# A change to a kernel

A Trainium2 kernel in raw Bass. Each change is traced through the code before it is run; then its result is given, and at the end why.

## The inputs

From the reference program:

~~~python
kernel_name = 'mk_adaln_ffn_d1_seqx_r4_30d875'
~~~

The reference program's inputs, by name, type and shape:

~~~text
x: float32 [2, 1024, 256]
cond_1024: float32 [2, 256]
L0_cond_weight: float32 [256, 256]
L0_ffn_router_w: float32 [8, 256]
L0_ffn_router_b: float32 [8]
L0_ffn_lang_w: float32 [4, 256]
L0_ffn_lang_b: float32 [4]
L0_ffn_w1: float32 [8, 256, 1024]
L0_ffn_b1: float32 [8, 1024]
L0_ffn_w2: float32 [8, 1024, 256]
L0_ffn_b2: float32 [8, 256]
~~~

## The kernel

This version passes the check below. Parts that the changes do not touch are left out, as marked.

~~~python
from contextlib import ExitStack
import concourse.bass as bass
from concourse import mybir
F32, F16 = mybir.dt.float32, mybir.dt.float16
F8 = mybir.dt.float8e4
BF16 = mybir.dt.bfloat16
I16, I32, U32 = mybir.dt.int16, mybir.dt.int32, mybir.dt.uint32
ALU, ACT, AX = mybir.AluOpType, mybir.ActivationFunctionType, mybir.AxisListType
ON_PE, ON_DVE = mybir.EngineType.PE, mybir.EngineType.DVE
RED = bass.bass_isa.ReduceOp
P = 128
NB, SEQ, D = 2, 1024, 256
E, L, F = 8, 4, 1024
NR = E + L
N = NB * SEQ
T = N // P
TB = T // NB
K = 2
NT = N * K // P + E - 1
WIDE = range(E, NT)
KD, KF = D // P, F // P
GH = KF // 2
ROW = D + E
ROW16 = 2 * ROW
EPS = 1e-8
HALF = KD * F
SLOTS = 4
RING = 3
OUTS = 5
ROWS = 5
WARM = 10
AHEAD = 2
DIRECT = 3
PLACE = (0, 4, 3, 8, 2, 3, 7, 9, 6, 5, 2, 1, 0, 5, 1, 2)
SPLIT_ORDER = (0, 2, 4, 6, 9, 8, 3, 7, 11, 1, 10, 12, 13, 14, 15, 5)
HIGHS = {0: (0, 2, 4, 6, 9), 1: (8, 3), 2: (7,), 3: (11,), 5: (1, 10), 7: (12,), 9: (13,), 11: (14,), 13: (15,), 15: (5,)}
LOWS = {1: (4,), 2: (6, 9, 8, 3), 3: (7,), 4: (11,), 5: (1, 10), 7: (12,), 9: (13,), 11: (14,), 13: (15,), 15: (5,)}
GROUPS = ((0, 2, 4), (6, 8, 11), (1, 9), (3, 7), (10, 12), (5, 13), (14, 15))
GRAM_BANKS = (7, 5, 6, 7, 5, 7, 5)
EARLY_GROUPS = 3
GRAMS = {4: 4, 7: 5, 9: 6}
XACT = 5
TURNED = 7
CURS = 5
BANKS_Y = 5
WIDTH_Y = D + NR
XCHUNKS = (0, 2, 4, 8, 12, 16)
BATCH = 8
NH = 2 * RING
BIG = 1e30
MAGIC = 1.5 * float(1 << 23)
FIELD_SCALE = 268 - 64
FIELD_GELU = 27
FIELD_MAX = 254
ULP = float(1 << 23)
ROUND = 1.5 * ULP
FIELD_H = 389 - 127
FIELD_HB = 267
FIELD_O = 113 + 64
C_GELU, C_H, C_O, C_P, NCUR = KF, KF + 1, KF + 2, KF + 3, KF + 4
def adaln_moe(nc, x, cond, cw, rw, rb, lw, lb, w1, b1, w2, b2, out):
    y_rows = nc.dram_tensor("y_rows", (N + P, ROW), F32, kind="Internal").ap()
# ... lines 63 to 67 left out
    with ctx:
        def sb(name, shape, dt=F32):
            return ctx.enter_context(nc.sbuf_tensor(name, shape, dt))
        def sem(name):
            return ctx.enter_context(nc.semaphore(name))
        wsp = sb("wsp", [P, E, 4 * HALF], F16)
# ... lines 74 to 83 left out
        def carve(n):
            at[0] += n
            assert at[0] <= 2 * HALF
            return scratch[:, at[0] - n:at[0]]
        W = carve(KD * D).rearrange("p (k d) -> p k d", k=KD)
        WT = carve(KD * D).rearrange("p (o i) -> p o i", o=KD)
# ... lines 90 to 100 left out
        iota = wsp[:, 4, 0:P * K * T].bitcast(I16).rearrange("p (s c) -> p s c", c=K * T)
        tilehot = wsp[:, 4, P * K * T:(P + NT) * K * T].rearrange("p (n c) -> p n c", c=K * T)
# ... lines 103 to 106 left out
        before = sb("before", [P, E, E])
        tok1 = sb("tok1", [P, K * T], I32)
        tok16 = sb("tok16", [P, K * T], F16)
        padi = sb("padi", [P, 1], I32)
        padf = sb("padf", [P, 1])
# ... lines 112 to 115 left out
        RL = rows[0:NR, 1, 0:D]
        biasr = sb("biasr", [P, NR])
        R = sb("R", [P, KD, NR])
# ... lines 119 to 149 left out
        slot = sb("slot", [P, 3, K * T], I16)
        idx = sb("idx", [P, NT], U32)
        warm = sb("warm", [P, 1])
        work = wsp[:, 4, (P + NT) * K * T:].bitcast(F32)
        route_at = [0]
        def share(*shape):
            n = 1
            for q in shape:
                n *= q
            route_at[0] += n
            assert route_at[0] <= 2 * HALF - (P + NT) * K * T // 2
            flat = work[:, route_at[0] - n:route_at[0]]
            return flat.rearrange("p (t e) -> p t e", t=shape[0]) if len(shape) == 2 else flat.rearrange(
                "p (k t e) -> p k t e", k=shape[0], t=shape[1])
        lg, lpp, le = share(T, NR), share(T, L + 1), share(T, L)
        tiles_i = share(NT - E, E)[0:1].bitcast(I32)
        padv = share(1, NT)[:, 0, :]
        eq, r2, oh = share(T, E), share(T, E), share(K, T, E)
        pex = payv[:, :, D:ROW]
        own = share(K, T, E)
        cmp = own[0:1].rearrange("p k t e -> p (k t e)")[:, 0:(NT - E) * E].rearrange("p (n e) -> p n e", e=E)
        h32 = pay[:, 0:2 * GH * P].rearrange("p (g n) -> p g n", g=2)
        hsp = pay[:, 2 * GH * P:2 * GH * P + NH * GH * P].bitcast(F16).rearrange(
            "p (h s c n) -> p h s c n", h=NH, s=2, c=GH)
        hraw = pay[:, 2 * GH * P:2 * GH * P + NH * GH * P].rearrange("p (h c n) -> p h c n", h=NH, c=GH)
        ohv = onehot[:, :].rearrange("p (s c) -> p s c", s=P)
        xwords = onehot[:, 0:RING * 2 * D].bitcast(F32).rearrange("p (r n) -> p r n", r=RING)
        xsp = onehot[:, 0:RING * 2 * D].rearrange("p (r s k n) -> p r s k n", r=RING, s=2, k=KD)
        outb = onehot[:, RING * 2 * D:(RING + OUTS) * 2 * D].bitcast(F32).rearrange("p (r n) -> p r n", r=OUTS)
        ps = ctx.enter_context(nc.psum_tensor("ps", [P, 8, 512], F32))
        HB, OB, XB, MB, SB, LB, RB = 0, 3, 6, 4, 5, 4, 2
        YMAX, YS, BM, BS, WS = 0, 128, 192, 384, 400
        ones_ready = sem("ones_ready"); ident_set = sem("ident_set"); ident_ready = sem("ident_ready")
        warm_ready = sem("warm_ready"); zero_ready = sem("zero_ready")
        consts = sem("consts"); iota_ready = sem("iota_ready"); consts2 = sem("consts2")
        cond_in = sem("cond_in"); cw_in = sem("cw_in"); rl_in = sem("rl_in"); b1_in = sem("b1_in"); bias_in = sem("bias_in")
        x_in = [sem(f"x_in{c}") for c in range(len(XCHUNKS) - 1)]
        w_in = [sem(f"w_in{i}") for i in range(max(PLACE) + 1)]
        b2_in = sem("b2_in"); pads_out = sem("pads_out"); x_copied = sem("x_copied"); y_written = sem("y_written")
        p_written = sem("p_written")
        cond_psum = sem("cond_psum"); wt_psum = sem("wt_psum"); wt_ready = sem("wt_ready"); rl_psum = sem("rl_psum")
        sq_ready = sem("sq_ready"); v_psum = sem("v_psum"); v_ready = sem("v_ready"); v_root = sem("v_root")
        d_ready = sem("d_ready"); rd_ready = sem("rd_ready"); d_psum = sem("d_psum"); wr_psum = sem("wr_psum")
# ... lines 193 to 197 left out
        p_exp = sem("p_exp"); p_sum = sem("p_sum"); p_inv = sem("p_inv"); picked = sem("picked"); p_ready = sem("p_ready"); counted = sem("counted"); ranked = sem("ranked")
        tile_hot = sem("tile_hot"); tok_hot = sem("tok_hot"); hot_ready = sem("hot_ready"); mapped = sem("mapped"); idx_ready = sem("idx_ready")
        te_ready = sem("te_ready")
        w_sq = sem("w_sq"); w_max = sem("w_max"); w_raw = sem("w_raw"); w_rounded = sem("w_rounded")
        gram_done, w_psum, w_scaled, w_t = (
            [sem(f"{name}{g}") for g in range(len(GROUPS))] for name in ("gram_done", "w_psum", "w_scaled", "w_t"))
        w_high = sem("w_high"); w_split = sem("w_split")
# ... lines 205 to 211 left out
        def parts_of(n):
            e = n // 2
            if n % 2 == 0:
                return [wsp[:, e, s * HALF:(s + 1) * HALF].rearrange("p (c d) -> p c d", d=D) for s in range(2)]
            both = wsp[:, e, 2 * HALF:4 * HALF].rearrange("p (c s d) -> p c s d", c=KF, s=2)
            return [both[:, :, s, :] for s in range(2)]
        def earlier(n):
            return [m for m in range(n) if PLACE[m] == PLACE[n]]
        def staged_flat(n):
            q = PLACE[n]
            if q < 4:
                return stage[:, q, :]
            e = (E - 1, 5, E - 2)[(q - 4) // 2]
            return wsp[:, e, q % 2 * 2 * HALF:(q % 2 + 1) * 2 * HALF].bitcast(F32)
        def staged(n):
            return staged_flat(n).rearrange("p (c d) -> p c d", d=D)
        def wait_split(eng, n):
            eng.wait_ge(w_split, SPLIT_ORDER.index(n) + 1)
        def group_of(n):
            return [n in halves for halves in GROUPS].index(True)
        def column(n):
            return [m for halves in GROUPS for m in halves].index(n)
        def of_group(ap, g):
            n = column(GROUPS[g][0])
            return ap[:, n:n + len(GROUPS[g])]
        def times_turned(j):
            return len([i for i in range(TURNED, j + 1) if i % RING == j % RING])
        def wait_turned(eng, j):
            if j < TURNED:
                eng.wait_ge(t_done, j + 1)
            else:
                eng.wait_ge(turned[j % RING], 16 * times_turned(j))
        def experts_of(engine, j, n):
            _, values = nc.values_load_multi_w_load_instructions(
                te[0:1, bass.ds(j, n)], engines=(engine,), min_val=0, max_val=E - 1,
                skip_runtime_bounds_check_because="te counts experts and is cut off at the last one")
            return values
        def lookup(engine):
            known = {}
            def expert(j):
                if j < E:
                    return j
                if j not in known:
                    n = min(BATCH, NT - j)
                    known.update(zip(range(j, j + n), experts_of(engine, j, n)))
                return known[j]
            return expert
        block = ctx.enter_context(nc.Block())
        @block.sync
        def _(sp):
# ... lines 262 to 265 left out
            sp.dma_start(b1r[:, :], b1.rearrange("e (c p) -> (e c) p", p=P)).then_inc(b1_in, 16)
            sp.dma_start(biasr[:, 0:E], rb.rearrange("(a n) -> a n", a=1).broadcast_to([P, E])).then_inc(bias_in, 16)
            sp.dma_start(biasr[:, E:NR], lb.rearrange("(a n) -> a n", a=1).broadcast_to([P, L])).then_inc(bias_in, 16)
            def load_weights(n):
                for m in earlier(n):
                    wait_split(sp, m)
                src = (w1_v if n % 2 == 0 else w2_v)[n // 2]
                dst = staged(n).rearrange("p (k a) d -> p k (a d)", k=KD if n % 2 == 0 else KF)
                sp.dma_start(dst, src).then_inc(w_in[PLACE[n]], 16)
            for n in (0, 4, 2, 11, 8, 6):
# ... lines 276 to 292 left out
            sp.dma_start(b2bc[:, :, :].rearrange("p e d -> p (e d)"),
                         b2.rearrange("(a e) d -> a (e d)", a=1).broadcast_to([P, E * D])).then_inc(b2_in, 16)
            for j in range(RING):
                sp.wait_ge(gathered[j], 16)
# ... lines 297 to 311 left out
        def _(pool):
# ... lines 313 to 315 left out
            g.memset(ident[:, :], 0.0).then_inc(ident_set, 1)
            pool.wait_ge(ident_set, 1)
            g.affine_select(out=ident[:, :], in_=ident[:, :], compare_op=ALU.not_equal, fill=1.0, base=0,
                            pattern=[[-1, P]], channel_multiplier=1).then_inc(ident_ready, 1)
            g.memset(tri[:, :], 1.0).then_inc(consts, 1)
            g.memset(ones32[:, :], 1.0).then_inc(consts, 1)
            g.iota(first[:, :], pattern=[[-1, E]], base=E, channel_multiplier=0).then_inc(consts, 1)
            g.iota(eids[:, :], pattern=[[1, E]], base=0, channel_multiplier=0).then_inc(consts, 1)
            g.iota(over_base[:, :], pattern=[[-P, E]], base=(E - 1) * P, channel_multiplier=0).then_inc(consts, 1)
            g.memset(before[:, :, :], float(P)).then_inc(consts, 1)
            g.iota(tok1[:, :], pattern=[[0, K], [SEQ, NB], [1, TB]], base=1, channel_multiplier=TB).then_inc(consts, 1)
            g.iota(padi[:, :], pattern=[[0, 1]], base=N + 1, channel_multiplier=1).then_inc(consts, 1)
            g.iota(tiles_i[:, :, :], pattern=[[P, NT - E], [0, E]], base=0, channel_multiplier=0).then_inc(consts, 1)
            g.iota(te[:, 0:E], pattern=[[1, E]], base=0, channel_multiplier=0).then_inc(consts, 1)
            g.memset(lpp[:, :, L:L + 1], 0.0).then_inc(consts, 1)
            g.memset(rows[:, 0, :], 0.0).then_inc(zero_ready, 1)
            pool.wait_ge(consts, 11)
            g.affine_select(out=tri[:, :], in_=tri[:, :], compare_op=ALU.is_gt, fill=0.0, base=0,
                            pattern=[[1, P]], channel_multiplier=-1).then_inc(consts2, 1)
            g.affine_select(out=before[:, :, :], in_=before[:, :, :], compare_op=ALU.is_gt, fill=0.0, base=0,
                            pattern=[[1, E], [-1, E]], channel_multiplier=0).then_inc(consts2, 1)
            g.tensor_copy(ident16[:, :], ident[:, :]).then_inc(consts2, 1)
            g.tensor_copy(padf[:, :], padi[:, :]).then_inc(consts2, 1)
            g.tensor_copy(tok16[:, :], tok1[:, :]).then_inc(consts2, 1)
            g.tensor_copy(homes[:, :], eids[:, :]).then_inc(consts2, 1)
            g.iota(iota[:, :, :], pattern=[[1, P], [0, K * T]], base=0, channel_multiplier=0).then_inc(iota_ready, 1)
            def over(ap, n):
                return ap.rearrange("p (t a) -> p t a", a=1).broadcast_to([P, T, n])
            pool.wait_ge(best, 1)
            g.tensor_tensor(pex, lg[:, :, 0:E], over(s1[:, 3, :], E), ALU.subtract).then_inc(p_in, 1)
            def scale_early(g_):
                pool.wait_ge(w_raw, g_ + 1)
                g.tensor_scalar(of_group(wround, g_), of_group(wraw, g_).bitcast(I32), 2.0 ** -24, ROUND, ALU.mult,
                                ALU.add).then_inc(w_rounded, 1)
                pool.wait_ge(w_rounded, g_ + 1)
                g.tensor_scalar(of_group(wscale, g_).bitcast(I32), of_group(wround, g_), -ULP,
                                (FIELD_SCALE + 1 + ROUND) * ULP, ALU.mult, ALU.add).then_inc(w_scaled[g_], 1)
                for n in GROUPS[g_]:
                    c = column(n)
                    last = g.tensor_scalar(wt[:, n:n + 1], wround[:, c:c + 1], -(ROUND + 1), 1.0, ALU.add, ALU.mult)
                last.then_inc(w_t[g_], 1)
            scale_early(0)
            pool.wait_ge(second, 1)
            g.tensor_tensor(pe1[:, 0, :], s1[:, 4, :], s1[:, 3, :], ALU.subtract).then_inc(p_in, 1)
            pool.wait_ge(p_exp, 2)
            g.tensor_scalar(pe1[:, 2, :], pe1[:, 1, :], 1.0, None, ALU.add).then_inc(p_sum, 1)
            pool.wait_ge(p_inv, 1)
            g.tensor_tensor(pex, pex, over(pe1[:, 1, :], E), ALU.mult).then_inc(p_ready, 1)
            pool.wait_ge(p_ready, 1)
            for b in range(NB):
                g.dma_start(y_tiles[:, b, :, D:ROW], payv[:, b * TB:(b + 1) * TB, D:ROW]).then_inc(p_written, 16)
            scale_early(1)
            scale_early(2)
            def gather(j):
                g.indirect_dma_start(out=rows[:, j % ROWS, :], out_offset=None, in_=y_rows,
                                     in_offset=bass.IndirectOffsetOnAxis(ap=idx[:, j:j + 1], axis=0)
                                     ).then_inc(gathered[j % ROWS], 16)
            pool.wait_ge(y_written, 16 * 4)
            pool.wait_ge(p_written, 16 * NB)
            pool.wait_ge(pads_out, 32)
            pool.wait_ge(idx_ready, 1)
            def gather_next(j):
                wait_turned(pool, j - ROWS)
                pool.wait_ge(cur_ready, j - ROWS + 1)
                gather(j)
            for j in range(ROWS):
                gather(j)
            for j in range(ROWS, ROWS + AHEAD):
                gather_next(j)
            for j in range(NT):
                if j + ROWS + AHEAD < NT:
                    gather_next(j + ROWS + AHEAD)
                if j < NT - 3:
                    pool.wait_ge(o_read, j + 1)
                    g.tensor_scalar(outb[:, j % OUTS, :], outb[:, j % OUTS, :], cur[:, j % CURS, C_P:NCUR], None,
                                    ALU.mult).then_inc(o_ready, 1)
                    pool.wait_ge(o_ready, j + 1)
                else:
                    pool.wait_ge(o_last, j - NT + 4)
                if j == 0:
                    pool.wait_ge(x_copied, 16 * NB)
                else:
                    pool.wait_ge(added, 16 * j)
                g.indirect_dma_start(out=out, out_offset=bass.IndirectOffsetOnAxis(ap=idx[:, j:j + 1], axis=0),
                                     in_=outb[:, j % OUTS, :], in_offset=None,
                                     compute_op=ALU.add).then_inc(added, 16)
            pool.wait_ge(added, 16 * NT)
        @block.tensor
        def _(pe):
            mm, tr = nc.tensor.matmul, nc.tensor.transpose
            def keep_warm(n, bank, width):
                for _ in range(n):
                    mm(ps[:, bank, 512 - width:512], ones[:, :], ones[:, 0:1].broadcast_to([P, width]), start=True, stop=True)
            pe.wait_ge(ones_ready, 1)
            keep_warm(8, 5, 256)
# ... lines 411 to 429 left out
            def transpose_x(q):
                if 2 * q in XCHUNKS:
                    pe.wait_ge(x_in[XCHUNKS.index(2 * q)], 16)
                if q >= 2:
                    pe.wait_ge(xt_ready, q - 1)
                for t in range(2):
                    for k in range(KD):
                        last = tr(ps[:, 6 + q % 2, (t * KD + k) * P:(t * KD + k + 1) * P],
                                  xin[:, 2 * q + t, k * P:(k + 1) * P], ident[:, :])
                last.then_inc(xt_psum, 1)
# ... lines 440 to 442 left out
            for b in range(NB):
                for o in range(KD):
                    last = mm(ps[:, 3, b * D + o * P:b * D + (o + 1) * P],
                              dcol[:, o, b:b + 1].broadcast_to([P, P]), ident[:, :], start=True, stop=True)
            last.then_inc(d_psum, 1)
            transpose_x(2)
            pe.wait_ge(rd_ready, 1)
            pe.wait_ge(wt_ready, 1)
            for k in range(KD):
                for o in range(KD):
                    last = mm(ps[:, LB, k * NB * NR:(k + 1) * NB * NR], WT[:, o, k * P:(k + 1) * P],
                              Rd[:, o, :, :].rearrange("p b n -> p (b n)"), start=(o == 0), stop=(o == KD - 1))
            last.then_inc(wr_psum, 1)
            transpose_x(3)
            def rows_of_y(t):
                pe.wait_ge(xt_ready, t // 2 + 1)
                if t >= BANKS_Y:
                    pe.wait_ge(lg_read, t - BANKS_Y + 1)
                for k in range(KD):
                    last = mm(ps[:, t % BANKS_Y, 0:WIDTH_Y], xT[:, t, k * P:(k + 1) * P], Wyr[:, t // TB, k, :],
                              start=(k == 0), stop=(k == KD - 1))
                last.then_inc(y_psum, 1)
            def gram(g):
                for h in range(g):
                    if GRAM_BANKS[h] == GRAM_BANKS[g]:
                        if h < EARLY_GROUPS:
                            pe.wait_ge(w_raw, h + 1)
                        else:
                            pe.wait_ge(w_scaled[h], 1)
                if GRAM_BANKS[g] == SB:
                    pe.wait_ge(nfb_ready, 1)
                for i, n in enumerate(GROUPS[g]):
                    pe.wait_ge(w_in[PLACE[n]], 16 * (len(earlier(n)) + 1))
                    half = staged_flat(n).bitcast(BF16).rearrange("p (a two) -> p a two", two=2)
                    for c in range(HALF // P):
                        cols = half[:, c * P:(c + 1) * P, 1]
                        last = mm(ps[:, GRAM_BANKS[g], i * P:(i + 1) * P], cols, cols, start=(c == 0),
                                  stop=(c == HALF // P - 1))
                last.then_inc(gram_done[g], 1)
            def sum_squares(g):
                if g < EARLY_GROUPS:
                    pe.wait_ge(w_sq, sum(len(h) for h in GROUPS[0:g + 1]))
                else:
                    pe.wait_ge(w_max, g - EARLY_GROUPS + 1)
                mm(ps[:, GRAM_BANKS[g], WS:WS + len(GROUPS[g])], ones32[:, :], of_group(wsum, g), start=True,
                   stop=True).then_inc(w_psum[g], 1)
            pe.wait_ge(consts, 11)
            pe.wait_ge(consts2, 6)
            pe.wait_ge(wyr_ready, 1)
            for t in range(T):
                rows_of_y(t)
                if t == 1:
                    pe.wait_ge(b1_in, 16)
                    tr(ps[:, SB, BM:BM + E * KF], b1r[:, :], ident[0:E * KF, 0:E * KF]).then_inc(b1_psum, 1)
                    transpose_x(4)
                if t == 3:
                    transpose_x(5)
                    pe.wait_ge(ym_ready, 1)
                    tr(ps[0:1, SB, YMAX:YMAX + P], ysm[:, :], ident[:, :]).then_inc(ym_psum, 1)
                if t == 4:
                    pe.wait_ge(y_max, 1)
                    mm(ps[:, SB, YS:YS + 1], ones32[0:1, :], ymax[0:1, 1:2], start=True, stop=True).then_inc(ys_psum, 1)
                    transpose_x(6)
                    transpose_x(7)
                    pe.wait_ge(b1_ready, 1)
                    pe.wait_ge(ys_ready, 1)
                    tr(ps[0:E, SB, 256:256 + P], bmx[:, :], ident[:, :]).then_inc(bm_psum, 1)
                if t == 7:
                    pe.wait_ge(b1_max, 1)
                    mm(ps[:, SB, BS:BS + E], bm8[:, 0:1].broadcast_to([E, P]), ident[0:E, 0:E], start=True,
                       stop=True).then_inc(bs_psum, 1)
            gram(0)
# ... lines 515 to 518 left out
            pe.wait_ge(picked, 1)
            mm(ps[:, 3, 0:E], ones[:, :], Mt[:, :], start=True, stop=True).then_inc(counted, 1)
            for h in range(2):
                place = ps[:, RB, h * T * E:(h + 1) * T * E]
                mm(place, tri[:, :], M16[:, :, :].rearrange("p t e -> p (t e)"), start=True, stop=False)
                if h:
                    mm(place.rearrange("p (t e) -> p t e", e=E), ones[:, :],
                       homes[:, :].rearrange("p (a e) -> p a e", a=1).broadcast_to([P, T, E]), start=False, stop=False)
                for t in range(T - 1):
                    last = mm(place[:, (t + 1) * E:T * E].rearrange("p (a e) -> p a e", e=E), ones[:, :],
                              M16[:, t:t + 1, :].broadcast_to([P, T - 1 - t, E]), start=False, stop=(t == T - 2))
            last.then_inc(ranked, 1)
            sum_squares(1)
            gram(2)
            keep_warm(4, 1, 512)
            sum_squares(2)
            pe.wait_ge(tok_hot, 1)
            for q in range(4):
                pe.wait_ge(hot_ready, q + 1)
                for c in range(q * K * T // 4, (q + 1) * K * T // 4):
                    last = mm(ps[:, MB, 0:NT], ohv[:, :, c], tilehot[:, :, c], start=(c == 0), stop=(c == K * T - 1))
            last.then_inc(mapped, 1)
            gram(3)
            keep_warm(WARM, 1, 512)
            expert = lookup(ON_PE)
            def transpose_rows(j):
                pe.wait_ge(gathered[j % ROWS], 16 * (j // ROWS + 1))
                if j:
                    pe.wait_ge(x_split, j)
                row = rows[:, j % ROWS, 0:D].bitcast(F16)
                to = ps[:, XB, 0:D].bitcast(F16)
                for q in range(2 * KD):
                    last = tr(to[:, q * P:(q + 1) * P], row[:, q * P:(q + 1) * P], ident16[:, :])
                last.then_inc(t_done, 1)
            def up_step(j, g, c):
                e = expert(j)
                steps = [(0, 0, 0), (0, 0, 1), (0, 1, 0), (0, 1, 1), (1, 0, 0), (1, 1, 0)]
                for q, (w, k, part) in enumerate(steps):
                    o = w * HALF + k * F + (g * GH + c) * P
                    last = mm(ps[:, HB + (2 * j + g) % RING, c * P:(c + 1) * P],
                              wsp[:, bass.ds(e, 1), o:o + P].rearrange("p a f -> p (a f)"),
                              xsp[:, j % RING, part, k, :], start=(q == 0), stop=(q == len(steps) - 1))
                return last
            def down_step(j, g, c):
                e = expert(j)
                cc = g * GH + c
                if j < DIRECT:
                    return mm(ps[:, OB + j % 2, 0:D], hraw[:, (2 * j + g) % NH, c, :], staged(2 * j + 1)[:, cc, :],
                              start=(cc == 0), stop=(cc == KF - 1))
                o = 2 * HALF + cc * 2 * D
                if j not in WIDE:
                    steps = ((0, 0, D), (0, D, D), (1, 0, D))
                else:
                    steps = ((0, 0, 2 * D), (1, 0, D))
                for q, (part, w, width) in enumerate(steps):
                    last = mm(ps[:, OB + j % 2, 0:width], hsp[:, (2 * j + g) % NH, part, c, :],
                              wsp[:, bass.ds(e, 1), o + w:o + w + width].rearrange("p a f -> p (a f)"),
                              start=(cc == 0 and q == 0), stop=(cc == KF - 1 and q == len(steps) - 1))
                return last
            def blocks(up, down):
                if up is not None:
# ... lines 580 to 636 left out
        def _(act):
# ... lines 638 to 647 left out
            def copy_xt(q):
                act.wait_ge(xt_psum, q + 1)
                a.activation(xT[:, 2 * q:2 * q + 2, :], ps[:, 6 + q % 2, :].rearrange("p (t n) -> p t n", t=2),
                             ACT.Copy).then_inc(xt_ready, 1)
# ... lines 652 to 656 left out
            def gram_sums(g):
                act.wait_ge(gram_done[g], 1)
                for i, n in enumerate(GROUPS[g]):
                    k = column(n)
                    if k >= 2:
                        act.wait_ge(w_sq, k - 1)
                    a.activation(gjunk[:, k % 2, :], ps[:, GRAM_BANKS[g], i * P:(i + 1) * P], ACT.Relu,
                                 accum_out=wsum[:, k:k + 1], saturate=False).then_inc(w_sq, 1)
            def copy_sums(g):
                act.wait_ge(w_psum[g], 1)
                a.activation(of_group(wraw, g), ps[:, GRAM_BANKS[g], WS:WS + len(GROUPS[g])], ACT.Copy).then_inc(w_raw, 1)
            def split_high(n):
                if n in (8, 9):
                    act.wait_ge(idx_ready, 1)
                    act.wait_ge(te_ready, 1)
                    act.wait_ge(p_ready, 1)
                if n in (10, 11):
                    wait_split(act, 6)
                    wait_split(act, 8)
                if n in (12, 13):
                    wait_split(act, 3)
                    wait_split(act, 7)
                    act.wait_ge(l2_done, 2)
                if n in (14, 15):
                    wait_split(act, 1)
                    wait_split(act, 9)
                    wait_split(act, 13)
                    act.wait_ge(l2_done, 1)
                act.wait_ge(w_in[PLACE[n]], 16 * (len(earlier(n)) + 1))
                act.wait_ge(w_scaled[group_of(n)], 1)
                a.activation(parts_of(n)[0], staged(n), ACT.Copy,
                             scale=wscale[:, column(n):column(n) + 1]).then_inc(w_high, 1)
# ... lines 689 to 698 left out
            act.wait_ge(p_in, 2)
            a.activation(pex, pex, ACT.Exp).then_inc(p_exp, 1)
            a.activation(pe1[:, 1, :], pe1[:, 0, :], ACT.Exp).then_inc(p_exp, 1)
            gram_sums(1)
            a.activation(warm[:, :], pe1[:, 0, 0:1], ACT.Gelu)
            split_high(0)
            copy_sums(1)
            gram_sums(2)
            split_high(2)
            copy_sums(2)
            split_high(4)
            split_high(6)
            split_high(9)
            def copy_x(j):
                act.wait_ge(t_done, j + 1)
                a.activation(xwords[:, j % RING, :], ps[:, XB, 0:D], ACT.Copy).then_inc(x_split, 1)
            def high_h(j):
                act.wait_ge(gelu_done, 2 * j + 1)
                a.activation(hsp[:, 2 * j % NH, 0, :, :].rearrange("p c n -> p (c n)"), h32[:, 0, :], ACT.Copy,
                             scale=cur[:, j % CURS, C_H:C_H + 1]).then_inc(h_high0, 1)
            def gelus(j, g):
                if g == 0:
                    act.wait_ge(cur_ready, j + 1)
                act.wait_ge(l1_done, 2 * j + g + 1)
                if j > DIRECT:
                    act.wait_ge(h_split, 2 * (j - 1 - DIRECT) + g + 1)
                for c in range(GH):
                    cc = g * GH + c
                    to = hraw[:, (2 * j + g) % NH, c, :] if j < DIRECT else h32[:, g, c * P:(c + 1) * P]
                    last = a.activation(to, ps[:, HB + (2 * j + g) % RING, c * P:(c + 1) * P], ACT.Gelu,
                                        bias=cur[:, j % CURS, cc:cc + 1], scale=cur[:, j % CURS, C_GELU:C_GELU + 1])
                last.then_inc(gelu_done, 1)
                if j >= DIRECT and g == 0:
                    high_h(j)
            def weigh(j):
                r = j % OUTS
                act.wait_ge(o_read, j + 1)
                a.activation(outb[:, r, :], outb[:, r, :], ACT.Copy, scale=cur[:, j % CURS, C_P:NCUR]).then_inc(o_last, 1)
            copy_x(0)
            copy_x(1)
            gelus(0, 0)
            for j in range(NT):
                gelus(j, 1)
                if j + 2 < XACT:
                    copy_x(j + 2)
                for n in HIGHS.get(2 * j + 1, ()):
                    split_high(n)
                if j == NT - 2:
                    weigh(NT - 3)
                if j + 1 < NT:
                    gelus(j + 1, 0)
                for n in HIGHS.get(2 * j + 2, ()):
                    split_high(n)
            weigh(NT - 2)
            weigh(NT - 1)
        @block.vector
        def _(dve):
            v = nc.vector
            steps = [0]
            def step(ins):
                steps[0] += 1
                ins.then_inc(dve_step, 1)
                dve.wait_ge(dve_step, steps[0])
            def beside(ins):
                steps[0] += 1
                ins.then_inc(dve_step, 1)
# ... lines 765 to 770 left out
            dve.wait_ge(v_psum, 1)
            v.tensor_scalar(dv[:, 0, :], ps[:, RB, 0:KD * NB], EPS, None, ALU.add).then_inc(v_ready, 1)
            dve.wait_ge(v_root, 1)
            step(v.reciprocal(dv[:, 2, :], dv[:, 1, :]))
# ... lines 775 to 786 left out
            def max_of_x(c):
                t0, t1 = XCHUNKS[c], XCHUNKS[c + 1]
                dve.wait_ge(x_in[c], 16)
                v.tensor_reduce(xmax[:, c:c + 1], xin[:, t0:t1, :].rearrange("p t d -> p (t d)"), AX.X, ALU.max,
                                apply_absolute_value=True).then_inc(x_max, 1)
# ... lines 792 to 810 left out
            dve.wait_ge(ym_psum, 1)
            v.tensor_reduce(ymax[0:1, 0:1], ps[0:1, SB, YMAX:YMAX + P], AX.X, ALU.max).then_inc(x_bound, 1)
            dve.wait_ge(x_bound, 1)
            v.scalar_tensor_tensor(out=ymax[0:1, 1:2], in0=ymax[0:1, 0:1], scalar=float(D), in1=ymax[0:1, 0:1],
# ... lines 815 to 821 left out
            def gram_max(g):
                m = len(GROUPS[g])
                dve.wait_ge(gram_done[g], 1)
                v.tensor_reduce(of_group(wsum, g), ps[:, GRAM_BANKS[g], 0:m * P].rearrange("p (h c) -> p h c", h=m),
                                AX.X, ALU.max).then_inc(w_max, 1)
            def scale_weights(g):
                dve.wait_ge(w_psum[g], 1)
                step(v.tensor_scalar(of_group(wround, g), ps[:, GRAM_BANKS[g], WS:WS + len(GROUPS[g])].bitcast(I32), 2.0 ** -24,
                                     ROUND, ALU.mult, ALU.add))
                v.tensor_scalar(of_group(wscale, g).bitcast(I32), of_group(wround, g), -ULP,
                                (FIELD_SCALE + 1 + ROUND) * ULP, ALU.mult, ALU.add).then_inc(w_scaled[g], 1)
                for n in GROUPS[g]:
                    c = column(n)
                    last = v.tensor_scalar(wt[:, n:n + 1], wround[:, c:c + 1], -(ROUND + 1), 1.0, ALU.add, ALU.mult)
                last.then_inc(w_t[g], 1)
            def split_low(n):
                hi, lo = parts_of(n)
                dve.wait_ge(w_high, SPLIT_ORDER.index(n) + 1)
                v.scalar_tensor_tensor(out=lo, in0=staged(n), scalar=wscale[:, column(n):column(n) + 1], in1=hi,
                                       op0=ALU.mult, op1=ALU.subtract).then_inc(w_split, 1)
            def scale_of_b1(t):
                if t == 0:
                    dve.wait_ge(bm_psum, 1)
                    v.tensor_reduce(bm8[:, :], ps[0:E, SB, 256:256 + P], AX.X, ALU.max).then_inc(b1_max, 1)
                if t == 8:
                    dve.wait_ge(bs_psum, 1)
                    step(v.tensor_scalar(bfield[:, :], ps[:, SB, BS:BS + E].bitcast(I32), 23, None,
                                         ALU.logical_shift_right))
                    v.tensor_scalar(nfb[:, :], bfield[:, :], -float(FIELD_HB), -float(FIELD_MAX), ALU.add,
                                    ALU.max).then_inc(nfb_ready, 1)
# ... lines 852 to 859 left out
            def over(ap, n):
                return ap.rearrange("p (t a) -> p t a", a=1).broadcast_to([P, T, n])
            def each(ap):
                return ap.rearrange("p (a e) -> p a e", a=1).broadcast_to([P, T, E])
# ... lines 864 to 877 left out
            def pick(k, logits, m, found):
                v.tensor_reduce(s1[:, m, :], logits, AX.X, ALU.max).then_inc(found, 1)
                dve.wait_ge(found, 1)
                step(v.tensor_tensor(eq[:, :, :], logits, over(s1[:, m, :], E), ALU.is_equal))
                step(v.tensor_tensor(eq[:, :, :], eq[:, :, :], each(first[:, :]), ALU.mult))
                step(v.tensor_reduce(s1[:, 1, :], eq[:, :, :], AX.X, ALU.max))
                step(v.tensor_tensor(oh[:, k, :, :], eq[:, :, :], over(s1[:, 1, :], E), ALU.is_equal))
            pick(0, route, 3, best)
            step(v.scalar_tensor_tensor(out=r2[:, :, :], in0=oh[:, 0, :, :], scalar=-BIG, in1=route,
# ... lines 887 to 895 left out
            step(v.tensor_scalar(tl[:, 1, :], tl[:, 0, :], MAGIC, MAGIC, ALU.add, ALU.max))
            step(v.scalar_tensor_tensor(out=tmask[:, :, :], in0=tl[:, 1:2, :].broadcast_to([P, E, E]), scalar=-MAGIC,
                                        in1=before[:, :, :], op0=ALU.add, op1=ALU.mult))
            step(v.tensor_reduce(base[:, 0, :], tmask[:, :, :], AX.X, ALU.add))
            step(v.tensor_tensor(base[:, 1, :], base[:, 0, :], over_base[:, :], ALU.add))
            dve.wait_ge(ranked, 1)
            step(v.scalar_tensor_tensor(out=eq[:, :, :], in0=ps[:, RB, 0:T * E].rearrange("p (t e) -> p t e", e=E),
                                        scalar=float(P), in1=each(base[:, 1, :]), op0=ALU.is_ge, op1=ALU.mult))
            step(v.tensor_tensor(eq[:, :, :], ps[:, RB, T * E:2 * T * E].rearrange("p (t e) -> p t e", e=E), eq[:, :, :],
                                 ALU.add))
            step(v.tensor_tensor(own[:, :, :, :], oh[:, :, :, :], eq[:, :, :].rearrange(
                "p (a t) e -> p a t e", a=1).broadcast_to([P, K, T, E]), ALU.mult))
            with nc.allow_low_precision(reason="slots are whole numbers below 2^13"):
                step(v.tensor_reduce(slot[:, 0, :], own[:, :, :, :].rearrange("p k t e -> p (k t) e"), AX.X, ALU.add))
            v.tensor_scalar(slot[:, 2, :], slot[:, 0, :], P - 1, None, ALU.bitwise_and)
            step(v.tensor_scalar(slot[:, 1, :], slot[:, 0, :], 7, None, ALU.logical_shift_right))
            def every(q, n):
                return slot[:, q:q + 1, :].broadcast_to([P, n, K * T])
            dve.wait_ge(iota_ready, 1)
            v.tensor_tensor(tilehot[:, :, :], iota[:, 0:NT, :], every(1, NT), ALU.is_equal).then_inc(tile_hot, 1)
            dve.wait_ge(tile_hot, 1)
            v.tensor_tensor(tilehot[:, :, :], tilehot[:, :, :], tok16[:, :].rearrange("p (a c) -> p a c", a=1).broadcast_to(
                [P, NT, K * T]), ALU.mult).then_inc(tok_hot, 1)
            for q in range(4):
                c0, c1 = q * K * T // 4, (q + 1) * K * T // 4
                v.tensor_tensor(ohv[:, :, c0:c1], iota[:, :, c0:c1], slot[:, 2:3, c0:c1].broadcast_to([P, P, c1 - c0]),
                                ALU.is_equal).then_inc(hot_ready, 1)
            step(v.tensor_scalar(ends[0:1, 0, :], tl[0:1, 1, :], -MAGIC, float(P), ALU.add, ALU.mult))
            step(v.tensor_tensor(ends[0:1, 1, :], ends[0:1, 0, :], base[0:1, 0, :], ALU.add))
            dve.wait_ge(mapped, 1)
            step(v.tensor_scalar(padv[:, :], ps[:, MB, 0:NT], 0.0, padf[:, 0:1], ALU.is_equal, ALU.mult))
            v.scalar_tensor_tensor(out=idx[:, :], in0=ps[:, MB, 0:NT], scalar=-1.0, in1=padv[:, :],
                                   op0=ALU.add, op1=ALU.add).then_inc(idx_ready, 1)
            step(v.tensor_tensor(cmp[:, :, :], tiles_i[:, :, :],
                                 ends[0:1, 1:2, :].broadcast_to([1, NT - E, E]), ALU.is_ge))
            step(v.tensor_reduce(tef[:, :], cmp[:, :, :], AX.X, ALU.add))
            v.tensor_scalar(te[:, E:NT], tef[:, :], float(E - 1), None, ALU.min).then_inc(te_ready, 1)
            wt2 = wt[:, :].rearrange("p (e w) -> p e w", w=2)
            def gelu_table(e0, e1):
                for g in sorted({group_of(2 * e) for e in range(e0, e1)}):
                    dve.wait_ge(w_t[g], 1)
                v.tensor_scalar(tab[:, e0:e1, C_GELU].bitcast(I32), wt2[:, e0:e1, 0], yg[:, 0:1], ULP, ALU.add,
                                ALU.mult).then_inc(tab_ready, 1)
            out_tables = [0]
            def out_table(e0, e1):
# ... lines 941 to 953 left out
            def copy_x(j):
                dve.wait_ge(t_done, j + 1)
                v.tensor_copy(xwords[:, j % RING, :], ps[:, XB, 0:D]).then_inc(x_split, 1)
            def expert_table(j):
                r, e = j % RING, expert(j)
                if j >= CURS:
                    dve.wait_ge(o_ready, j - CURS + 1)
                if j <= E:
                    dve.wait_ge(tab_ready, (1, 1, 1, 3, 3, 5, 5, 7, 8)[j])
                dve.wait_ge(gathered[j % ROWS], 16 * (j // ROWS + 1))
                n = C_GELU + 1 if j < DIRECT else C_P
                v.tensor_copy(cur[:, j % CURS, 0:n], tab[:, bass.ds(e, 1), 0:n].rearrange("p a c -> p (a c)"))
                v.tensor_copy(cur[:, j % CURS, C_P:NCUR], rows[:, j % ROWS, bass.ds(e + D, 1)]).then_inc(cur_ready, 1)
            def parts_of_h(j, g):
                return [hsp[:, (2 * j + g) % NH, part, :, :].rearrange("p c n -> p (c n)") for part in range(2)]
            def high_h(j):
                dve.wait_ge(gelu_done, 2 * j + 2)
                v.tensor_scalar(parts_of_h(j, 1)[0], h32[:, 1, :], cur[:, j % CURS, C_H:C_H + 1], None,
                                ALU.mult).then_inc(h_high1, 1)
            def low_h(j, g):
                hi, lo = parts_of_h(j, g)
                dve.wait_ge(h_high1 if g else h_high0, j - DIRECT + 1)
                v.scalar_tensor_tensor(out=lo, in0=h32[:, g, :], scalar=cur[:, j % CURS, C_H:C_H + 1], in1=hi,
                                       op0=ALU.mult, op1=ALU.subtract).then_inc(h_split, 1)
            def rows_out(j):
# ... lines 979 to 984 left out
                if j < DIRECT:
                    v.tensor_tensor(outb[:, r, :], ps[:, OB + j % 2, 0:D], b2bc[:, e, :], ALU.add).then_inc(o_read, 1)
                    return
                v.scalar_tensor_tensor(out=outb[:, r, :], in0=ps[:, OB + j % 2, 0:D], scalar=cur[:, j % CURS, C_O:C_O + 1],
                                       in1=b2bc[:, bass.ds(e, 1), :].rearrange("p a d -> p (a d)"),
                                       op0=ALU.mult, op1=ALU.add).then_inc(o_sum if j in WIDE else o_read, 1)
                if j in WIDE:
                    dve.wait_ge(o_sum, WIDE.index(j) + 1)
                    v.scalar_tensor_tensor(out=outb[:, r, :], in0=ps[:, OB + j % 2, D:2 * D], scalar=cur[:, j % CURS, C_O:C_O + 1],
                                           in1=outb[:, r, :], op0=ALU.mult, op1=ALU.add).then_inc(o_read, 1)
            gelu_table(0, 3)
            gram_max(3)
            split_low(0)
            expert_table(0)
            split_low(2)
            expert_table(1)
            scale_weights(3)
            for j in range(NT):
                if j > NT - 4:
                    rows_out(j - 1)
                if j >= DIRECT:
                    high_h(j)
                    low_h(j, 1)
                if XACT <= j + 2 < TURNED:
                    copy_x(j + 2)
                if 2 * j in GRAMS:
# ... lines 1011 to 1038 left out
_INS = ["x", "cond_1024", "L0_cond_weight", "L0_ffn_router_w", "L0_ffn_router_b", "L0_ffn_lang_w", "L0_ffn_lang_b",
        "L0_ffn_w1", "L0_ffn_b1", "L0_ffn_w2", "L0_ffn_b2"]
def kernel(**inputs):
# ... lines 1042 to 1047 left out
    for name in _INS:
        a = _np.ascontiguousarray(inputs[name])
        arrays[f"in_{name}"] = a
        args.append(nc.dram_tensor(f"in_{name}", a.shape, _mybir.dt.from_np(a.dtype), kind="ExternalInput").ap())
    args.append(nc.dram_tensor("out_0", (N + P, D), _mybir.dt.float32, kind="ExternalOutput").ap())
# ... lines 1053 to 1056 left out
~~~

## The check

Each version is built for the chip and then run in the instruction-level simulator with its race detector on. The run must end, and the outputs must be finite and agree with the reference within bounds. A version can fail by a data race, a semaphore race, a deadlock, NaN or inf, wrong values, a read of memory that it has not written, or a refusal by the build. The simulator fills memory that was never written with NaN and refuses most reads of bytes that still belong to an earlier tile.

## Change 1, to the kernel above

~~~diff
--- before.py
+++ after.py
@@ -28,7 +28,8 @@
 RING = 3
 OUTS = 5
 ROWS = 5
-WARM = 10
+WARM = 4
+FRONT = 8
 AHEAD = 2
 DIRECT = 3
 PLACE = (0, 4, 3, 8, 2, 3, 7, 9, 6, 5, 2, 1, 0, 5, 1, 2)
@@ -177,7 +178,7 @@
         xsp = onehot[:, 0:RING * 2 * D].rearrange("p (r s k n) -> p r s k n", r=RING, s=2, k=KD)
         outb = onehot[:, RING * 2 * D:(RING + OUTS) * 2 * D].bitcast(F32).rearrange("p (r n) -> p r n", r=OUTS)
         ps = ctx.enter_context(nc.psum_tensor("ps", [P, 8, 512], F32))
-        HB, OB, XB, MB, SB, LB, RB = 0, 3, 6, 4, 5, 4, 2
+        HB, OB, XB, MB, SB, LB, RB = 0, 3, 6, (4, 5), 5, 4, 2
         YMAX, YS, BM, BS, WS = 0, 128, 192, 384, 400
         ones_ready = sem("ones_ready"); ident_set = sem("ident_set"); ident_ready = sem("ident_ready")
         warm_ready = sem("warm_ready"); zero_ready = sem("zero_ready")
@@ -234,6 +235,8 @@
         def of_group(ap, g):
             n = column(GROUPS[g][0])
             return ap[:, n:n + len(GROUPS[g])]
+        def tiles_of(part):
+            return (0, FRONT) if part == 0 else (FRONT, NT)
         def times_turned(j):
             return len([i for i in range(TURNED, j + 1) if i % RING == j % RING])
         def wait_turned(eng, j):
@@ -367,6 +370,8 @@
             scale_early(1)
             scale_early(2)
             def gather(j):
+                if j == FRONT:
+                    pool.wait_ge(idx_ready, 2)
                 g.indirect_dma_start(out=rows[:, j % ROWS, :], out_offset=None, in_=y_rows,
                                      in_offset=bass.IndirectOffsetOnAxis(ap=idx[:, j:j + 1], axis=0)
                                      ).then_inc(gathered[j % ROWS], 16)
@@ -471,6 +476,8 @@
                             pe.wait_ge(w_scaled[h], 1)
                 if GRAM_BANKS[g] == SB:
                     pe.wait_ge(nfb_ready, 1)
+                    if g >= EARLY_GROUPS:
+                        pe.wait_ge(idx_ready, 2)
                 for i, n in enumerate(GROUPS[g]):
                     pe.wait_ge(w_in[PLACE[n]], 16 * (len(earlier(n)) + 1))
                     half = staged_flat(n).bitcast(BF16).rearrange("p (a two) -> p a two", two=2)
@@ -532,13 +539,19 @@
             gram(2)
             keep_warm(4, 1, 512)
             sum_squares(2)
-            pe.wait_ge(tok_hot, 1)
-            for q in range(4):
-                pe.wait_ge(hot_ready, q + 1)
-                for c in range(q * K * T // 4, (q + 1) * K * T // 4):
-                    last = mm(ps[:, MB, 0:NT], ohv[:, :, c], tilehot[:, :, c], start=(c == 0), stop=(c == K * T - 1))
-            last.then_inc(mapped, 1)
+            def map_slots(part):
+                n0, n1 = tiles_of(part)
+                pe.wait_ge(tok_hot, part + 1)
+                for c in range(K * T):
+                    if part == 0 and c % (K * T // 4) == 0:
+                        pe.wait_ge(hot_ready, c // (K * T // 4) + 1)
+                    last = mm(ps[:, MB[part], 0:n1 - n0], ohv[:, :, c], tilehot[:, n0:n1, c], start=(c == 0),
+                              stop=(c == K * T - 1))
+                last.then_inc(mapped, 1)
+            map_slots(0)
             gram(3)
+            pe.wait_ge(w_raw, 2)
+            map_slots(1)
             keep_warm(WARM, 1, 512)
             expert = lookup(ON_PE)
             def transpose_rows(j):
@@ -912,20 +925,31 @@
             def every(q, n):
                 return slot[:, q:q + 1, :].broadcast_to([P, n, K * T])
             dve.wait_ge(iota_ready, 1)
-            v.tensor_tensor(tilehot[:, :, :], iota[:, 0:NT, :], every(1, NT), ALU.is_equal).then_inc(tile_hot, 1)
-            dve.wait_ge(tile_hot, 1)
-            v.tensor_tensor(tilehot[:, :, :], tilehot[:, :, :], tok16[:, :].rearrange("p (a c) -> p a c", a=1).broadcast_to(
-                [P, NT, K * T]), ALU.mult).then_inc(tok_hot, 1)
+            def hot_tiles(part):
+                n0, n1 = tiles_of(part)
+                v.tensor_tensor(tilehot[:, n0:n1, :], iota[:, n0:n1, :], every(1, n1 - n0), ALU.is_equal).then_inc(tile_hot, 1)
+            def hot_tokens(part):
+                n0, n1 = tiles_of(part)
+                dve.wait_ge(tile_hot, part + 1)
+                v.tensor_tensor(tilehot[:, n0:n1, :], tilehot[:, n0:n1, :], tok16[:, :].rearrange(
+                    "p (a c) -> p a c", a=1).broadcast_to([P, n1 - n0, K * T]), ALU.mult).then_inc(tok_hot, 1)
+            def slots_out(part):
+                n0, n1 = tiles_of(part)
+                dve.wait_ge(mapped, part + 1)
+                step(v.tensor_scalar(padv[:, n0:n1], ps[:, MB[part], 0:n1 - n0], 0.0, padf[:, 0:1], ALU.is_equal, ALU.mult))
+                v.scalar_tensor_tensor(out=idx[:, n0:n1], in0=ps[:, MB[part], 0:n1 - n0], scalar=-1.0, in1=padv[:, n0:n1],
+                                       op0=ALU.add, op1=ALU.add).then_inc(idx_ready, 1)
+            hot_tiles(0)
+            hot_tokens(0)
             for q in range(4):
                 c0, c1 = q * K * T // 4, (q + 1) * K * T // 4
                 v.tensor_tensor(ohv[:, :, c0:c1], iota[:, :, c0:c1], slot[:, 2:3, c0:c1].broadcast_to([P, P, c1 - c0]),
                                 ALU.is_equal).then_inc(hot_ready, 1)
+            hot_tiles(1)
             step(v.tensor_scalar(ends[0:1, 0, :], tl[0:1, 1, :], -MAGIC, float(P), ALU.add, ALU.mult))
+            slots_out(0)
+            hot_tokens(1)
             step(v.tensor_tensor(ends[0:1, 1, :], ends[0:1, 0, :], base[0:1, 0, :], ALU.add))
-            dve.wait_ge(mapped, 1)
-            step(v.tensor_scalar(padv[:, :], ps[:, MB, 0:NT], 0.0, padf[:, 0:1], ALU.is_equal, ALU.mult))
-            v.scalar_tensor_tensor(out=idx[:, :], in0=ps[:, MB, 0:NT], scalar=-1.0, in1=padv[:, :],
-                                   op0=ALU.add, op1=ALU.add).then_inc(idx_ready, 1)
             step(v.tensor_tensor(cmp[:, :, :], tiles_i[:, :, :],
                                  ends[0:1, 1:2, :].broadcast_to([1, NT - E, E]), ALU.is_ge))
             step(v.tensor_reduce(tef[:, :], cmp[:, :, :], AX.X, ALU.add))
@@ -995,6 +1019,7 @@
             gelu_table(0, 3)
             gram_max(3)
             split_low(0)
+            slots_out(1)
             expert_table(0)
             split_low(2)
             expert_table(1)
~~~

### Trace

1. The diff, hunk by hunk.
- Constants: `WARM` goes from 10 to 4, and `FRONT = 8` is new.
- `MB` becomes `(4, 5)`: the slot map uses PSUM bank 4 for part 0 and bank 5 for part 1.
- `tiles_of(part)`: tiles 0..8 or 8..NT.
- Pool `gather(j)`: at `j == FRONT` it waits for `idx_ready` 2.
- PE `gram(g)`: a late group in bank 5 waits for `idx_ready` 2.
- PE: the map matmuls become `map_slots(0)`, `gram(3)`, a wait for `w_raw` 2, and `map_slots(1)`; `mapped` is incremented twice.
- DVE: `tilehot` is built in two parts (`tile_hot` and `tok_hot` twice each); `padv` and `idx` are made by `slots_out` (`idx_ready` twice).
- DVE: `slots_out(1)` moves behind `te_ready` and behind `gram_max(3)` and `split_low(0)`.

2. Shapes. N = 2048, T = 16, K*T = 32, and NT = 4096/128 + 7 = 39. Part 0 is 8 columns and part 1 is 31. The matmul outputs of 8 and 31 fp32 columns each fit one 2 KiB bank. `tilehot[:, n0:n1, c]` has 31 elements at step 32, the same form of operand as before. The DVE operations in `slots_out` each take one PSUM tensor and SBUF others; `padv[:, n0:n1]` and `idx[:, n0:n1]` are plain slices. All are legal.

3. Bank 5: does `map_slots(1)` meet an earlier reader? Bank 5 is SB, with b1 and y statistics, and `GRAM_BANKS[1] = 5`. `gram(1)` waits for `nfb_ready`, which ends the DVE reads seen of BS. Group 1 is read by ACT in `gram_sums(1)` and then `copy_sums(1)`, whose increment brings `w_raw` to 2. `pe.wait_ge(w_raw, 2)` stands right before `map_slots(1)`, so those ACT reads are over. The next writers of bank 5 are `gram(4)` and `gram(6)`, since `GRAM_BANKS[4] = GRAM_BANKS[6] = 5`. Both have g >= 3 and so wait for `idx_ready` 2, which comes after the last DVE read of part 1. The bank is guarded on both sides.

4. Bank 4: `map_slots(0)` reuses the bank of the old map. The next user is `OB + 1`, in `down_step(1, ...)`. It needs gathered rows, and the Pool gathers only after `idx_ready` 1, that is after both reads in `slots_out(0)`. Closed.

5. Counters. Part 0: `tile_hot` 1, `tok_hot` 1, `hot_ready` 1..4, `mapped` 1, `idx_ready` 1. Part 1: `tile_hot` 2, `tok_hot` 2, `mapped` 2, `idx_ready` 2. DVE alone increments `tile_hot`, `tok_hot` and `idx_ready`, in queue order; PE alone increments `mapped`. Each printed wait for 2 can be met only by the second increment.

6. Is there a cycle? `slots_out(1)` needs `mapped` 2, so PE must pass `gram(3)` and `w_raw` 2. `gram(3)` is in bank 7 and needs `w_raw` 1 and `w_in` for halves 3 and 7. `gram_max(3)`, before `slots_out(1)` on DVE, needs `gram_done[3]`, which PE gives before `map_slots(1)`. `split_low(0)` needs `w_high` 1, from ACT's `split_high(0)`, which waits for `w_scaled[0]`. `tok_hot` 2 comes after `slots_out(0)`, which needs only `mapped` 1. The Pool reaches gather 8 at loop trip j = 1, after gathers 0..7. No printed cycle appears.

7. Which bytes does part 1 keep alive longer? `tilehot` and `work` (with `padv`) lie in `wsp[:, 4, ...]`, the final home of expert 4's weights, halves 8 and 9. In fp16 elements: `iota` [0, 4096), `tilehot` [4096, 5344), `work` [5344, 8192). Part 1 of `tilehot` is 4096 + 8*32 = 4352 up to 5344.

8. Who overwrites them? `parts_of(9)`: n is odd, e = 4, and `both = wsp[:, e, 2 * HALF:4 * HALF]`, with HALF = 2048, so it is [4096, 8192). It is viewed as (c, s, d) with d = 256; the high part is s = 0, blocks [4096, 4352), [4608, 4864), [5120, 5376), and so on. The second and third lie over part-1 columns of `tilehot`; later blocks run through `work`.

9. What does ACT wait for before that write? `if n in (8, 9): act.wait_ge(idx_ready, 1)`, `act.wait_ge(te_ready, 1)`, `act.wait_ge(p_ready, 1)`. The diff leaves these lines as they are. Formerly `idx_ready` 1 meant that the whole map had been read by PE and `padv` consumed. Now `idx_ready` 1 covers part 0 only. `te_ready` follows `hot_tokens(1)` on DVE, so the part-1 writes of `tilehot` are issued ahead of it, but `te_ready` says nothing of PE's reads in `map_slots(1)` or of `slots_out(1)`, which comes later in DVE order.

10. Does another wait of `split_high(9)` close the gap? `w_in[PLACE[9]]` is `w_in[5]` at 16, with `earlier(9)` empty; `gram(2)` on PE already needed it, ahead of `map_slots(0)`. `w_scaled[group_of(9)]` is group 2, set by `scale_early(2)` after `w_raw` 3, which derives from `sum_squares(2)`, again ahead of `map_slots(0)`. ACT's preceding work is `split_high(0)`, 2, 4, 6, with halves in groups 0 and 1; their waits are equally early, and `staged` for them lies in other places. ACT's first wait on later PE work, `copy_x(0)` on `t_done`, stands after `split_high(9)`. Nothing orders the write behind `map_slots(1)`.

11. In the other direction, PE's waits before `map_slots(1)` are `tok_hot` 2, `gram(3)`'s waits and `w_raw` 2; none waits for `w_high`. So ACT's write to [4608, 4864) and PE's read of `tilehot[:, 16:24, c]` (elements 4608..4863) are unordered. The same holds for DVE's `padv` write and read against ACT's blocks in `work` wherever they share bytes. On timing, once `te_ready` is up, PE may still be in `gram(3)` (2 x 16 matmuls), so the overlap is also likely in practice; weight values would then enter the slot map and give false indices.

12. Remaining places. `ohv` in `onehot` is reused by `xwords` after `t_done`; that increment is on a transpose issued after `map_slots(1)`, and the Trainium skill's TensorE page states that MATMULs complete in program order. `idx[:, 8:39]` written while the Pool reads columns 0..7 touches other bytes, and gather 8 waits for 2. `WARM` = 4 only drops filler matmuls into bank 1.

13. Weighing. Banks, counters and gathers are covered. The unchanged `act.wait_ge(idx_ready, 1)` guarding expert 4's slot is too weak for a second part. Two engines touch the same SBUF bytes with no order on any schedule, which a race detector should report before wrong indices reach the output. Hidden lines 276-292 of `block.sync` could delay `w_in[5]`, but PE already needs it earlier, in `gram(2)`. The forecast is a data race.

Verdict before the run: it fails with a data race (chance of passing: 4 in 100).

### Result

The version failed with a data race.

~~~text
RaceCondition: Single-core race (core 0)
WRITE(wsp) without proper synchronization with prior op READ(wsp) which is PE instruction #340, but this WRITE is only synchronized with PE instructions through #307.
Prior Instruction I-1139 :  PE Matmult wait:S[tok_hot]>=2 out=[dt.float32@ps_set+2560:[[4096, 128], [1, 31]]] in=[dt.float16@wsp_set+37120:[[65536, 128], [32, 31]], dt.float16@onehot_set:[[4096, 128], [32, 128]]] start_tensor_calc=True stop_tensor_calc=False tile_size=(128, 128) tile_position=(0, 0) 
Current Instruction I-11615 : ACT Activation wait:S[w_scaled2]>=1 out=[dt.float16@wsp_set+36864:[[65536, 128], [512, 8], [1, 256]]] in=[dt.float32@wsp_set+30720:[[32768, 128], [1, 2048]], 0, dt.float32@wscale_set+7:[[16, 128], [1, 1]], 0] func=ActivationFunctionType.Copy  update:S[w_high]++1
~~~

## Trying a fix

Steps 9 to 11 found it. I-1139 is a `map_slots(1)` matmul reading `tilehot` from column 8 on (37120 is 4 * 8192 + 4352); I-11615 is `split_high(9)` writing from 36864. ACT needs `idx_ready` 2, which covers PE's reads and `padv` alike.

~~~diff
--- before.py
+++ after.py
@@ -681,5 +681,5 @@
             def split_high(n):
                 if n in (8, 9):
-                    act.wait_ge(idx_ready, 1)
+                    act.wait_ge(idx_ready, 2)
                     act.wait_ge(te_ready, 1)
                     act.wait_ge(p_ready, 1)
~~~

`idx_ready` 2 follows `mapped` 2 and the last read of `padv`, so expert 4's bytes are free. `slots_out(1)` needs only `w_high` 1, already given by `split_high(0)`, and `gram(3)`, so no printed cycle arises. The new risk is a left-out load order that makes halves 3 or 7 wait for a later split; a second hidden race is also possible. Both look unlikely. Chance of passing: 88 in 100.

The patched version passed the check.

The run confirms that `idx_ready` 2 cures the race in the simulator; the patched version was not run on a chip. It gives up the overlap of `split_high(9)` with `map_slots(1)`. "needs only `w_high` 1" is false: `w_raw` 2, `tok_hot` 2 and `w_t` are awaited too. "`padv` alike" holds for the wait, yet half 9's high blocks miss `padv`. The load-order risk was a guess at left-out lines.

## Why change 1 failed

The rule is that a write into reused SBUF bytes must be ordered, directly or through other waits, after every earlier read of those bytes on another engine. The architecture skill page calls unsynced concurrent access to the same memory a real hazard.

Before the change, the one increment of `idx_ready` came after the only `mapped`, so a wait for 1 covered all of PE's reads.

A chip would be exposed too: weights written early could enter the slot map and give false indices. This was not run on a chip.

The trace in hindsight. The forecast was right, for the right cause. Step 9 decided it, and steps 7, 8 and 10 gave the overlap and ruled out the other waits.

Step 11 left open where DVE's `padv` accesses and ACT's blocks share bytes; they share none. `padv` starts after 192 + 80 + 64 + 248 = 584 floats of `work`, so it covers elements 6512 to 6589. The high blocks nearby are [6144, 6400) and [6656, 6912), so ACT's write of half 9 shares no byte with it.

Step 13 touched left-out sync lines only to set them aside. The patched version's pass settles the doubts of steps 3 to 6 for this check.

To carry over. When a stage is split in two and its completion semaphore now counts once per part, recheck every old wait on that semaphore, including those in unchanged code that guard reuse of the stage's buffer: a wait for 1 now covers only the first part.
